# A change to a kernel

A Trainium2 kernel in raw Bass. Each change is traced through the code before it is run; then its result is given, and at the end why.

## The inputs

From the reference program:

~~~python
kernel_name = 'mk_gnn_preln_d4_gnn_r32_6caad2'
~~~

The reference program's inputs, by name, type and shape:

~~~text
x: float32 [50000, 128]
src: int32 [50000]
dst: int32 [50000]
edge_attr_64: float32 [50000, 64]
edge_attr_8: float32 [50000, 8]
edge_type_8: int32 [50000]
edge_weight: float32 [50000]
L0_gnn_ln1_g: float32 [128]
L0_gnn_ln1_b: float32 [128]
L0_gnn_W1: float32 [8, 128, 128]
L0_gnn_root1: float32 [128, 128]
L0_gnn_b1: float32 [128]
L0_gnn_ln2_g: float32 [128]
L0_gnn_ln2_b: float32 [128]
L0_gnn_W2: float32 [8, 128, 128]
L0_gnn_root2: float32 [128, 128]
L0_gnn_b2: float32 [128]
L1_gnn_Wq: float32 [128, 128]
L1_gnn_bq: float32 [128]
L1_gnn_Wk: float32 [128, 128]
L1_gnn_bk: float32 [128]
L1_gnn_Wv: float32 [128, 128]
L1_gnn_bv: float32 [128]
L1_gnn_Wo: float32 [128, 128]
L1_gnn_bo: float32 [128]
L1_gnn_edge_bias: float32 [8, 8]
L1_gnn_W1: float32 [128, 128]
L1_gnn_b1: float32 [128]
L1_gnn_W2: float32 [128, 128]
L1_gnn_b2: float32 [128]
L1_gnn_g1: float32 [128]
L1_gnn_be1: float32 [128]
L1_gnn_g2: float32 [128]
L1_gnn_be2: float32 [128]
L2_gnn_W_msg1: float32 [128, 192]
L2_gnn_Wih1: float32 [384, 128]
L2_gnn_Whh1: float32 [384, 128]
L2_gnn_bih1: float32 [384]
L2_gnn_bhh1: float32 [384]
L2_gnn_W_msg2: float32 [128, 192]
L2_gnn_Wih2: float32 [384, 128]
L2_gnn_Whh2: float32 [384, 128]
L2_gnn_bih2: float32 [384]
L2_gnn_bhh2: float32 [384]
L3_gnn_W0: float32 [128, 128]
L3_gnn_gru_w_ih: float32 [384, 128]
L3_gnn_gru_w_hh: float32 [384, 128]
L3_gnn_gru_b_ih: float32 [384]
L3_gnn_gru_b_hh: float32 [384]
L3_gnn_lin_w: float32 [128, 128]
L3_gnn_lin_b: float32 [128]
~~~

## The kernel

This version passes the check below. Parts that the changes do not touch are left out, as marked.

~~~python
from contextlib import ExitStack
import concourse.bass as bass
from concourse import mybir
P = 128
D = 128
RELATIONS = 8
HEADS = 8
HEAD_DIM = D // HEADS
EDGE_DIM = 64
B = 4
SLOTS = 4
EPS = 1e-5
# ... lines 13 to 23 left out
class At:
    def __init__(self, turn, slot):
        self.turn, self.s = turn, slot
        self.b = turn * SLOTS + slot
    def back(self, k):
        s = (self.s - k) % SLOTS
        return At(self.turn + (self.s - k - s) // SLOTS, s)
    def has(self, k):
        return not isinstance(self.turn, int) or self.b >= k
# ... lines 33 to 37 left out
    def did(self, step):
        assert self.steps[self.at_step % len(self.steps)] == step, (step, self.at_step)
        self.at_step += 1
        return self.sem, 1
    def after(self, at, step):
        return self.sem, at.b * len(self.steps) + (self.steps.index(step) + 1)
class Moves:
    def __init__(self, nc, name, n):
        self.sems, self.n = [nc.alloc_semaphore(f"{name}{s}") for s in range(SLOTS)], n
    def did(self, at):
        return self.sems[at.s], 16
    def after(self, at):
        return self.sems[at.s], (at.turn + 1) * (16 * self.n)
# ... lines 51 to 53 left out
def batches(eng, turns, *stages):
    lags = max(lag for _, lag in stages)
    peeled = 2 if lags <= SLOTS else 3
    def each(at):
        for stage, lag in stages:
            if at.has(lag) and not (isinstance(at.turn, int) and at.b - lag >= SLOTS * turns):
                stage(at.back(lag))
    for b in range(peeled * SLOTS):
        each(At(b // SLOTS, b % SLOTS))
    with eng.Fori(peeled, turns) as turn:
        for slot in range(SLOTS):
            each(At(turn, slot))
    for b in range(SLOTS * turns, SLOTS * turns + lags):
        each(At(b // SLOTS, b % SLOTS))
# ... lines 68 to 98 left out
        self.T, self.turns = T, T // (SLOTS * B)
# ... lines 100 to 108 left out
        self.before = sb("before", [P, P])
# ... lines 110 to 121 left out
def sort_edges(nc, g, src, dst, edge_type, edge_weight, edge_attr_8, edge_attr_64, records, embedding):
    T = g.T
    with Pass(nc, "sort") as w:
# ... lines 125 to 134 left out
        free = [w.sb(f"free{k}", [P, T]) for k in range(2)]
# ... lines 136 to 178 left out
        def one_hots(dve, digit_ready, steps, pe_used):
            def stage(at):
                dve.wait_ge(*digit_ready.after(at, "digit"))
                if at.has(SLOTS):
                    dve.wait_ge(*pe_used(at.back(SLOTS)))
                for j in range(B):
                    dve.tensor_scalar(one_hi[at.s][:, j, :], iota[:, 0:P], digit[at.s][:, j, 0:1], None, ALU.is_equal)
                    last = dve.tensor_scalar(one_lo[at.s][:, j, :], iota[:, 0:T], digit[at.s][:, j, 1:2], None,
                                             ALU.is_equal)
                last.then_inc(*steps.did("one_hots"))
            return stage
        act_c = w.steps("act_c", "digit")
        dve_c = w.steps("dve_c", "one_hots")
        pe_c = w.steps("pe_c", "counted")
        zeroed, scanned, offset = w.sem("zeroed"), w.sem("scanned"), w.sem("offset")
        with nc.Block() as block:
            @block.scalar
            def _(act):
                def stage(at):
                    if at.has(SLOTS):
                        act.wait_ge(*dve_c.after(at.back(SLOTS), "one_hots"))
# ... lines 200 to 202 left out
            def _(dve):
                batches(dve, g.turns, (one_hots(dve, act_c, dve_c, lambda at: pe_c.after(at, "counted")), 0))
# ... lines 205 to 214 left out
                dve.scalar_tensor_tensor(free[0][:, :], dst_f[:, :], 1.0, count[:, :], ALU.add, ALU.subtract).then_inc(scanned, 1)
# ... lines 216 to 222 left out
            def _(pe):
                pe.matmul(total[:, :], zeros16[:, 0:P], zeros16[:, 0:T], start=True, stop=False,
                          skip_group_check=True).then_inc(zeroed, 1)
                def stage(at):
                    pe.wait_ge(*dve_c.after(at, "one_hots"))
                    for j in range(B):
                        last = pe.matmul(total[:, :], one_hi[at.s][:, j, :], one_lo[at.s][:, j, :],
                                         start=False, stop=False, skip_group_check=True)
                    last.then_inc(*pe_c.did("counted"))
                batches(pe, g.turns, (stage, 0))
                pe.matmul(total[:, :], zeros16[:, 0:P], zeros16[:, 0:T], start=False, stop=True,
                          skip_group_check=True).then_inc(zeroed, 1)
                pe.wait_ge(scanned, 3)
                pe.matmul(total[:, 0:1], g.before[:, :], upto[:, T - 1:T], start=True, stop=True).then_inc(offset, 1)
        hi_t, hi_t16 = w.slots("hi_t", [P, B, P]), w.slots("hi_t16", [P, B, P], F16)
        pairs16 = w.slots("pairs16", [P, B, P], F16)
        row = w.slots("row", [P, B, RECORD])
        place, place_i = w.slots("place", [P, B]), w.slots("place_i", [P, B], I32)
        junk = w.sb("junk", [P, T])
        hi_ps = w.ps("hi_ps", [P, B, P], F16)
        same_ps = w.ps("same_ps", [P, B, P])
        more_ps = [w.ps(f"more_ps{k}", [P, T]) for k in range(2)]
        at_ps = [w.ps(f"at_ps{k}", [P, T]) for k in range(2)]
        act_d, act_r, act_t = w.steps("act_d", "digit"), w.steps("act_r", "row"), w.steps("act_t", "hi_t16", "hi_t")
        dve_a = w.steps("dve_a", "one_hots")
        dve_p = w.steps("dve_p", "pairs")
        dve_f = w.steps("dve_f", *[f"free{j}" for j in range(B)])
        dve_r = w.steps("dve_r", *[f"place{j}" for j in range(B)], "place_i")
        pe_t, pe_s = w.steps("pe_t", "hi_ps"), w.steps("pe_s", "same_ps")
        pe_r = w.steps("pe_r", *[f"{x}{j}" for j in range(B) for x in ("more", "at")])
        got, stored = w.moves("got", 1), w.moves("stored", B)
        gate = w.sem("gate")
        embed = Embed(w, g, *embedding)
        with nc.Block() as block:
            @block.sync
            def _(sp):
                embed.affine.load(sp)
                def load(at):
                    if at.has(SLOTS):
                        sp.wait_ge(*stored.after(at.back(SLOTS)))
                    sp.dma_start(row[at.s][:, :, FIELDS:RECORD],
                                 columns_of(edge_attr_64, T)[:, at.columns(), :]).then_inc(*got.did(at))
                batches(sp, g.turns, *embed.stages(sp, embed.sp), (load, 1))
                for stores in embed.stores:
                    stores.all_of(sp, g.turns)
            @block.scalar
            def _(act):
                def copy_digit(at):
                    if at.has(SLOTS):
                        act.wait_ge(*dve_a.after(at.back(SLOTS), "one_hots"))
                    act.copy(digit[at.s][:, :, :], digits[:, at.columns(), :]).then_inc(*act_d.did("digit"))
                def copy_hi(at):
                    act.wait_ge(*pe_t.after(at, "hi_ps"))
                    if at.has(SLOTS):
                        act.wait_ge(*pe_r.after(at.back(SLOTS), f"at{B - 1}"))
                    act.copy(hi_t16[at.s][:, :, :], hi_ps[:, :, :]).then_inc(*act_t.did("hi_t16"))
                    act.copy(hi_t[at.s][:, :, :], hi_ps[:, :, :]).then_inc(*act_t.did("hi_t"))
                def copy_row(at):
                    if at.has(SLOTS):
                        act.wait_ge(*stored.after(at.back(SLOTS)))
                    act.copy(row[at.s][:, :, 0:FIELDS], g.record[:, at.columns(), :]).then_inc(*act_r.did("row"))
                batches(act, g.turns, (copy_digit, 0), (copy_hi, 1), (copy_row, 2), *embed.stages(act, embed.act))
            @block.vector
            def _(dve):
                def pairs(at):
                    dve.wait_ge(*pe_s.after(at, "same_ps"))
                    if at.has(SLOTS):
                        dve.wait_ge(*pe_r.after(at.back(SLOTS), f"at{B - 1}"))
                    dve.tensor_tensor(pairs16[at.s][:, :, :], same_ps[:, :, :],
                                      g.before[:, :].unsqueeze(1).to_broadcast([P, B, P]),
                                      ALU.mult).then_inc(*dve_p.did("pairs"))
                def find(at, j):
                    dve.wait_ge(*pe_r.after(at, f"at{j}"))
                    if j:
                        dve.wait_ge(*dve_r.after(at, f"place{j - 1}"))
                    dve.tensor_tensor_reduce(out=junk[:, :], in0=at_ps[j % 2][:, :], in1=one_lo[at.s][:, j, :],
                                             scale=1.0, scalar=0.0, op0=ALU.mult, op1=ALU.add,
                                             accum_out=place[at.s][:, j:j + 1]).then_inc(*dve_r.did(f"place{j}"))
                    if j == B - 1:
                        if at.has(SLOTS):
# ... lines 303 to 328 stand in the diff
                def turn(at):
                    pe.wait_ge(*dve_a.after(at, "one_hots"))
                    if at.has(1):
                        pe.wait_ge(*act_t.after(at.back(1), "hi_t"))
                    for j in range(B):
                        last = pe.transpose(hi_ps[:, j, :], one_hi[at.s][:, j, :], ident16[:, :])
                    last.then_inc(*pe_t.did("hi_ps"))
                def same(at):
                    pe.wait_ge(*act_t.after(at, "hi_t16"))
                    if at.has(1):
                        pe.wait_ge(*dve_p.after(at.back(1), "pairs"))
                    for j in range(B):
                        last = pe.matmul(same_ps[:, j, :], hi_t16[at.s][:, j, :], hi_t16[at.s][:, j, :],
                                         start=True, stop=True)
                    last.then_inc(*pe_s.did("same_ps"))
                def lookup(at):
                    pe.wait_ge(*act_t.after(at, "hi_t"))
                    pe.wait_ge(*dve_p.after(at, "pairs"))
                    for j in range(B):
                        if j >= 2:
                            pe.wait_ge(*dve_f.after(at, f"free{j - 2}"))
                        elif at.has(1):
                            pe.wait_ge(*dve_f.after(at.back(1), f"free{j + B - 2}"))
                        pe.matmul(more_ps[j % 2][:, :], one_hi[at.s][:, j, :], one_lo[at.s][:, j, :],
                                  start=True, stop=True).then_inc(*pe_r.did(f"more{j}"))
                        if j:
                            pe.wait_ge(*dve_f.after(at, f"free{j - 1}"))
                        elif at.has(1):
                            pe.wait_ge(*dve_f.after(at.back(1), f"free{B - 1}"))
                        if j >= 2:
                            pe.wait_ge(*dve_r.after(at, f"place{j - 2}"))
                        elif at.has(1):
                            pe.wait_ge(*dve_r.after(at.back(1), f"place{j + B - 2}"))
                        pe.matmul(at_ps[j % 2][:, :], hi_t[at.s][:, j, :], free[j % 2][:, :], start=True, stop=False)
                        pe.matmul(at_ps[j % 2][:, :], pairs16[at.s][:, j, :], one_lo[at.s][:, j, :],
                                  start=False, stop=True).then_inc(*pe_r.did(f"at{j}"))
                batches(pe, g.turns, (turn, 0), (same, 1), (lookup, 2))
            @block.gpsimd
            def _(pool):
                def scatter(at):
                    pool.wait_ge(*act_r.after(at, "row"))
                    pool.wait_ge(*got.after(at))
                    pool.wait_ge(*dve_r.after(at, "place_i"))
                    pool.sem_inc(gate, 1)
                    for j in range(B):
                        pool.indirect_dma_start(
                            out=records[:, :], out_offset=bass.IndirectOffsetOnAxis(ap=place_i[at.s][:, j:j + 1], axis=0),
                            in_=row[at.s][:, j, :], in_offset=None).then_inc(*stored.did(at))
                batches(pool, g.turns, *embed.stages(pool, embed.pool), (scatter, 3))
                stored.all_of(pool, g.turns)
def read_order(nc, g, records):
    T = g.T
    with Pass(nc, "order") as w:
        loaded, chain, ready, spread = (w.sem(n) for n in ("loaded", "chain", "ready", "spread"))
        spare, other = w.sb("spare", [P, T]), w.sb("other", [P, T])
        place_i = w.sb("place_i", [P, 1], I32)
        place = w.sb("place", [P, 1])
        number = w.sb("number", [P, 1])
        diag = [w.sb(f"diag{k}", [P, P]) for k in range(2)]
        mask = w.sb("mask", [P, P])
        after = w.sb("after", [P, P])
        first_ps, last_ps = w.ps("first_ps", [P, P]), w.ps("last_ps", [P, P])
        with nc.Block() as block:
            @block.sync
            def _(sp):
                sp.dma_start(g.record[:, :, :], columns_of(records, T)[:, :, 0:FIELDS]).then_inc(loaded, 16)
            @block.gpsimd
            def _(pool):
                pool.iota(place_i[:, :], pattern=[[1, 1]], base=-1, channel_multiplier=T).then_inc(ready, 1)
                pool.affine_select(out=after[:, :], in_=g.ones[:, :], pattern=[[-1, P]], compare_op=ALU.is_gt,
                                   fill=0.0, base=0, channel_multiplier=1).then_inc(ready, 1)
            @block.tensor
            def _(pe):
                pe.wait_ge(spread, 1)
                pe.matmul(first_ps[:, :], g.ones[:, :], diag[0][:, :], start=True, stop=True)
                pe.matmul(last_ps[:, :], g.ones[:, :], diag[1][:, :], start=True, stop=True).then_inc(spread, 1)
            @block.vector
            def _(dve):
                n = 0
                def then(ins):
                    nonlocal n
                    n += 1
                    ins.then_inc(chain, 1)
                    dve.wait_ge(chain, n)
                dve.wait_ge(loaded, 16)
                dve.wait_ge(ready, 2)
                target = g.record[:, :, DST]
                first, last = g.record[:, 0, DST:DST + 1], g.record[:, T - 1, DST:DST + 1]
                then(dve.tensor_copy(g.src[:, :], g.record[:, :, SRC]))
                then(dve.tensor_copy(g.dst[:, :], target))
                then(dve.memset(g.record[:, 0, SAME:SAME + 1], 0.0))
                then(dve.tensor_tensor(g.record[:, 1:T, SAME], g.record[:, 1:T, DST], g.record[:, 0:T - 1, DST],
                                       ALU.is_equal))
                then(dve.tensor_scalar(g.far_flag[:, :], g.record[:, :, SAME], 1.0, FAR, ALU.subtract, ALU.mult))
                then(dve.tensor_copy(g.far_flag_back[:, 0:T - 1], g.far_flag[:, 1:T]))
                then(dve.memset(g.far_flag_back[:, T - 1:T], -FAR))
                then(dve.tensor_scalar(spare[:, :], target, first, None, ALU.is_equal))
                then(dve.tensor_scalar(other[:, :], target, last, None, ALU.is_equal))
                then(dve.tensor_reduce(number[:, :], spare[:, :], AX.X, ALU.add))
                then(dve.tensor_scalar(g.in_first[:, :], spare[:, :], 1.0, FAR, ALU.subtract, ALU.mult))
                then(dve.tensor_scalar(g.in_last[:, :], other[:, :], 1.0, FAR, ALU.subtract, ALU.mult))
                then(dve.tensor_copy(place[:, :], place_i[:, :]))
                then(dve.tensor_tensor(g.first_end[:, :], place[:, :], number[:, :], ALU.add))
                then(dve.tensor_scalar(diag[0][:, :], g.ident[:, :], first, None, ALU.mult))
                dve.tensor_scalar(diag[1][:, :], g.ident[:, :], last, None, ALU.mult).then_inc(spread, 1)
                dve.wait_ge(spread, 2)
                then(dve.scalar_tensor_tensor(g.carries[:, :], first_ps[:, :], last, g.before[:, :],
                                              ALU.is_equal, ALU.mult))
                then(dve.scalar_tensor_tensor(mask[:, :], last_ps[:, :], first, after[:, :], ALU.is_equal, ALU.mult))
                then(dve.tensor_scalar(g.far_before[:, :], mask[:, :], 1.0, FAR, ALU.subtract, ALU.mult))
                then(dve.scalar_tensor_tensor(mask[:, :], first_ps[:, :], last, g.before[:, :], ALU.is_equal, ALU.mult))
                then(dve.tensor_scalar(g.far_after[:, :], mask[:, :], 1.0, FAR, ALU.subtract, ALU.mult))
def gatherer(pool, w, g, gate, gathered, free_after, *sources):
    copied = w.steps("numbers", *[f"numbers{k}" for k in range(len(sources))])
    numbers = [w.slots(f"numbers{k}_", [P, B], I32) for k in range(len(sources))]
    def stage(at):
        if at.has(SLOTS):
            pool.wait_ge(*gathered.after(at.back(SLOTS)))
            for wait in free_after(at.back(SLOTS)):
                pool.wait_ge(*wait)
# ... lines 449 to 511 left out
def relational_sums(nc, name, g, table, weights, sums_table):
    T = g.T
    groups = ((2, 5), (5, RELATIONS))
    with Pass(nc, name) as w:
# ... lines 516 to 538 left out
        with nc.Block() as block:
# ... lines 540 to 558 left out
            def _(pe):
                def turn(at):
# ... lines 561 to 566 left out
                def products(at):
                    pe.wait_ge(loaded, 16)
                    pe.wait_ge(*act_t.after(at, "rows_t"))
                    for c in (0, 2):
# ... lines 571 to 576 left out
                        for h, (a, b) in enumerate(groups):
# ... lines 578 to 580 left out
                            elif at.has(1):
# ... lines 582 to 586 left out
                batches(pe, g.turns, (turn, 0), (products, 1))
# ... lines 588 to 744 left out
        forth, back = w.sb("forth", [P, T]), w.sb("back", [P, T])
# ... lines 746 to 799 left out
class Norm:
    def __init__(self, w, name, factors=None):
        self.factors = factors
        self.stats = w.slots(f"{name}_stats", [P, B, 6])
        self.moments = w.slots(f"{name}_moments", [P, B, 2])
        self.variance = w.slots(f"{name}_variance", [P, B])
        self.scale = w.slots(f"{name}_scale", [P, B])
        self.shift = w.slots(f"{name}_shift", [P, B])
        self.minus_half = w.sb(f"{name}_minus_half", [P, B])
        self.gate, self.set = w.sem(f"{name}_gate"), w.sem(f"{name}_set")
        self.measured = w.steps(f"{name}_measured", "stats", "moments", "variance")
        self.rooted = w.steps(f"{name}_rooted", "scale")
        self.shifted = w.steps(f"{name}_shifted", *(["shift"] if factors is None else ["factor", "shift"]))
# ... lines 813 to 818 left out
    def aggregate(self, dve, at):
        dve.wait_ge(*self.measured.after(at, "stats"))
        dve.sem_inc(self.gate, 1)
        for j in range(B):
            last = dve.bn_aggr(self.moments[at.s][:, j, :], self.stats[at.s][:, j, :])
        last.then_inc(*self.measured.did("moments"))
    def add_eps(self, dve, at):
        dve.wait_ge(*self.measured.after(at, "moments"))
        if at.has(SLOTS):
            dve.wait_ge(*self.rooted.after(at.back(SLOTS), "scale"))
        dve.tensor_scalar(self.variance[at.s][:, :], self.moments[at.s][:, :, 1], EPS, None,
# ... lines 830 to 842 left out
    def make_shift(self, dve, at, shift_used):
# ... lines 844 to 850 left out
        dve.scalar_tensor_tensor(self.shift[at.s][:, :], self.moments[at.s][:, :, 0], -1.0, self.scale[at.s][:, :],
                                 ALU.mult, ALU.mult).then_inc(*self.shifted.did("shift"))
    def relu(self, act, at, out, rows):
        act.wait_ge(*self.shifted.after(at, "shift"))
        for j in range(B):
            last = act.activation(out[:, j, :], rows[:, j, :], ACT.Relu, bias=self.shift[at.s][:, j:j + 1],
                                  scale=self.scale[at.s][:, j:j + 1])
        return last
class Affine:
# ... lines 860 to 868 left out
    def scale(self, act, at, out, rows):
        act.wait_ge(*self.norm.shifted.after(at, "shift"))
        for j in range(B):
            last = act.activation(out[:, j, :], rows[:, j, :], ACT.Identity, bias=self.norm.shift[at.s][:, j:j + 1],
# ... lines 873 to 923 left out
class Embed:
    def __init__(self, w, g, x, gain, offset, x_plus_h, table):
# ... lines 926 to 944 left out
        def moments(dve, at):
            dve.wait_ge(*got.after(at))
            first.take_moments(dve, at, rows[at.s])
        def shift(dve, at):
# ... lines 949 to 956 left out
        def shift_again(dve, at):
            second.make_shift(dve, at, lambda a: affine.scaled.after(a, "scaled"))
        def apply(dve, at):
# ... lines 960 to 978 left out
        self.dve = (apply, 4), (shift_again, 3), (shift, 1), (add, 2), (moments, 0)
        self.act = (gelu, 4), (relu, 1), (scale, 3)
        self.pool = (root_again, 2), (root, 0)
    def stages(self, eng, which):
        return [(lambda at, stage=stage: stage(eng, at), lag) for stage, lag in which]
def between(nc, g, sums_table, table, root, bias, gain, offset, out_table):
    T = g.T
    with Pass(nc, "between") as w:
# ... lines 987 to 996 left out
        pe_r = w.steps("pe_r", "root_ps")
        act_t, act_o = w.steps("act_t", "rows_t"), w.steps("act_o", "out")
        dve_c = w.steps("dve", "conv")
        with nc.Block() as block:
# ... lines 1001 to 1021 left out
            def _(pe):
                def turn(at):
# ... lines 1024 to 1027 left out
                def product(at):
# ... lines 1029 to 1033 left out
                    rows_times(pe, root_ps[at.s % 2], rows_t[at.s], weight[:, :], added).then_inc(*pe_r.did("root_ps"))
                batches(pe, g.turns, (turn, 0), (product, 1))
            @block.scalar
            def _(act):
                def copy(at):
                    act.wait_ge(*pe_s.after(at, "t_ps"))
                    if at.has(SLOTS):
                        act.wait_ge(*pe_r.after(at.back(SLOTS), "root_ps"))
# ... lines 1042 to 1051 left out
            def _(dve):
# ... lines 1053 to 1055 left out
                def add(at):
                    dve.wait_ge(*pe_r.after(at, "root_ps"))
# ... lines 1058 to 1064 left out
                def shift(at):
                    norm.make_shift(dve, at, lambda a: affine.scaled.after(a, "scaled"))
                def apply(at):
                    affine.apply_gain(dve, at, inner[at.s])
                    affine.apply_offset(dve, at, inner[at.s])
                batches(dve, g.turns, (apply, 5), (shift, 4), (add, 1))
def project(nc, g, sums_table, table, root, bias, x_plus_h, w_qkv, b_qkv, x_table, h_table, q_table, kv_table):
    T = g.T
    with Pass(nc, "project") as w:
# ... lines 1074 to 1085 left out
        pe_t, pe_r, pe_h = w.steps("pe_t", "t_ps"), w.steps("pe_r", "root_ps"), w.steps("pe_h", "h_ps")
# ... lines 1087 to 1090 left out
        with nc.Block() as block:
# ... lines 1092 to 1124 left out
            def _(pe):
                def turn(at):
# ... lines 1127 to 1130 left out
                def product(at):
# ... lines 1132 to 1136 left out
                    rows_times(pe, root_ps[at.s % 2], rows_t[at.s], weight[:, :], added).then_inc(*pe_r.did("root_ps"))
# ... lines 1138 to 1149 left out
                batches(pe, g.turns, (turn, 0), (product, 1), (turn_h, 5), (heads, 6))
            @block.scalar
            def _(act):
                def copy(at):
                    act.wait_ge(*pe_t.after(at, "t_ps"))
                    if at.has(SLOTS):
                        act.wait_ge(*pe_r.after(at.back(SLOTS), "root_ps"))
# ... lines 1157 to 1169 left out
            def _(dve):
# ... lines 1171 to 1173 left out
                def add(at):
                    dve.wait_ge(*pe_r.after(at, "root_ps"))
# ... lines 1176 to 1187 left out
                def shift(at):
# ... lines 1189 to 1196 left out
                batches(dve, g.turns, (evacuate, 7), (shift, 4), (add, 1))
# ... lines 1198 to 1390 left out
def gated_unit(nc, name, g, sums_table, width, edge_sums, h_table, w_msg_t, w_ih_t, w_hh_t, b_ih, b_hh, out_table,
# ... lines 1392 to 1394 left out
    with Pass(nc, name) as w:
# ... lines 1396 to 1423 left out
        with nc.Block() as block:
# ... lines 1425 to 1465 left out
            def _(pool):
                free = lambda at: [pe_t.after(at, "e_ps")] + ([stored_e.after(at)] if first else [])
                gather = gatherer(pool, w, g, gate, gathered, free, (sums_table, g.end, sums, 0, width))
# ... lines 1469 to 1474 left out
            def _(pe):
                def turn(at):
# ... lines 1477 to 1520 left out
                batches(pe, g.turns, (turn, 0), (message, 1), (gates, 2))
# ... lines 1522 to 1554 left out
            def _(dve):
# ... lines 1556 to 1598 left out
                def shift(at):
# ... lines 1600 to 1602 left out
                else:
                    batches(dve, g.turns, (copy, 0), (shift, 6), (mix, 4), (add_x, 4), (gated, 2))
# ... lines 1605 to 1664 left out
def finish(nc, g, sums_table, rows_table, x_table, weight, inverse_root, lin_w_t, lin_b, out):
    T = g.T
    with Pass(nc, "finish") as w:
# ... lines 1668 to 1678 left out
        with nc.Block() as block:
# ... lines 1680 to 1701 left out
            def _(pe):
                def turn(at):
# ... lines 1704 to 1721 left out
                batches(pe, g.turns, (times_lin, 2), (times_weight, 1), (turn, 0))
# ... lines 1723 to 1759 left out
def graph_layers(nc, a, T, out):
    rows = P * T
    def table(name, width, more=0):
        return nc.dram_tensor(name, (rows + more, width), F32, kind="Internal").ap()
# ... lines 1764 to 1831 left out
~~~

## The check

Each version is built for the chip and then run in the instruction-level simulator with its race detector on. The run must end, and the outputs must be finite and agree with the reference within bounds. A version can fail by a data race, a semaphore race, a deadlock, NaN or inf, wrong values, a read of memory that it has not written, or a refusal by the build. The simulator fills memory that was never written with NaN and refuses most reads of bytes that still belong to an earlier tile.

## Change 1, to the kernel above

~~~diff
--- before.py
+++ after.py
@@ -303,26 +303,28 @@
                             dve.wait_ge(*stored.after(at.back(SLOTS)))
                         dve.wait_ge(*dve_r.after(at, f"place{B - 1}"))
                         dve.tensor_copy(place_i[at.s][:, :], place[at.s][:, :]).then_inc(*dve_r.did("place_i"))
-                def places(at):
-                    for j in range(B):
-                        dve.wait_ge(*pe_r.after(at, f"more{j}"))
-                        if j:
-                            dve.wait_ge(*dve_f.after(at, f"free{j - 1}"))
-                            dve.wait_ge(*pe_r.after(at, f"at{j - 1}"))
-                        elif at.has(1):
-                            dve.wait_ge(*dve_f.after(at.back(1), f"free{B - 1}"))
-                            dve.wait_ge(*pe_r.after(at.back(1), f"at{B - 1}"))
-                        dve.tensor_tensor(free[(j + 1) % 2][:, :], more_ps[j % 2][:, :], free[j % 2][:, :],
-                                          ALU.add).then_inc(*dve_f.did(f"free{j}"))
-                        if j:
-                            find(at, j - 1)
-                        elif at.has(1):
-                            find(at.back(1), B - 1)
+                def column(at, j):
+                    dve.wait_ge(*pe_r.after(at, f"more{j}"))
+                    if j:
+                        dve.wait_ge(*dve_f.after(at, f"free{j - 1}"))
+                        dve.wait_ge(*pe_r.after(at, f"at{j - 1}"))
+                    elif at.has(1):
+                        dve.wait_ge(*dve_f.after(at.back(1), f"free{B - 1}"))
+                        dve.wait_ge(*pe_r.after(at.back(1), f"at{B - 1}"))
+                    dve.tensor_tensor(free[(j + 1) % 2][:, :], more_ps[j % 2][:, :], free[j % 2][:, :],
+                                      ALU.add).then_inc(*dve_f.did(f"free{j}"))
+                    if j:
+                        find(at, j - 1)
+                    elif at.has(1):
+                        find(at.back(1), B - 1)
                 for norm in embed.norms:
                     norm.prepare(dve)
                 dve.wait_ge(embed.affine.loaded, 2 * 16)
-                batches(dve, g.turns, (one_hots(dve, act_d, dve_a, lambda at: dve_r.after(at, f"place{B - 1}")), 0),
-                        *embed.stages(dve, embed.dve), (pairs, 1), (places, 2))
+                apply, shift_again, shift, add, moments = embed.stages(dve, embed.dve)
+                columns = [(lambda at, j=j: column(at, j), 2) for j in range(B)]
+                batches(dve, g.turns, columns[0],
+                        (one_hots(dve, act_d, dve_a, lambda at: dve_r.after(at, f"place{B - 1}")), 0),
+                        shift_again, shift, columns[1], apply, columns[2], add, columns[3], moments, (pairs, 1))
                 find(At(g.turns - 1, SLOTS - 1), B - 1)
             @block.tensor
             def _(pe):
~~~

### Trace

1. The diff, in order.
   - `places(at)`, a loop over j of four columns, becomes `column(at, j)`, the body for one j. It touches `free[0..1]`, `more_ps[0..1]`, `at_ps[0..1]` and `one_lo` (through `find`), `junk`, `place`, `place_i`, and semaphores `pe_r`, `dve_f`, `dve_r`, `stored`.
   - `embed.stages(dve, embed.dve)` is unpacked into `apply, shift_again, shift, add, moments`.
   - `columns` holds four stages of lag 2, each with its own `j=j`.
   - The Vector `batches` order changes from one_hots(0), apply(4), shift_again(3), shift(1), add(2), moments(0), pairs(1), places(2) to column0(2), one_hots(0), shift_again(3), shift(1), column1(2), apply(4), column2(2), add(2), column3(2), moments(0), pairs(1).
   - The closing `find(At(g.turns - 1, SLOTS - 1), B - 1)` and all streams of the other engines are unchanged.

2. Unpacking. `self.dve = (apply, 4), (shift_again, 3), (shift, 1), (add, 2), (moments, 0)` gives five pairs in exactly the order of the five names. `stages` returns `(lambda, lag)` pairs, so each name is a valid stage. Each column lambda takes one `at` and binds `j=j`, and `batches` calls `stage(at.back(lag))`. The bindings are sound.

3. Builder assertions in `did`. `dve_f` must go free0, free1, free2, free3. In an iteration the columns come in that order. `dve_r` must go place0, place1, place2, place3, place_i. Column1 calls `find(at, 0)`, column2 `find(at, 1)`, column3 `find(at, 2)`, and the next batch's column0 calls `find(at.back(1), 3)`, which also does place_i. For batch 0, `at.has(1)` is false and column0 runs no find. For the last batch the trailing `find` supplies place3 and place_i. The assertions hold, including in the tail.

4. Are any waits lost with the removed block? The removed waits are `more{j}`, `free{j-1}` with `at{j-1}`, and for j = 0 `free3` with `at3` of the previous batch. All five reappear in `column`. The write to `free[(j + 1) % 2]` therefore still follows the PE's read of that buffer. No memory access gains a weaker guard here.

5. Trip b = 0 on the Vector engine. Columns have lag 2 and are skipped because `at.has(2)` is false. one_hots(0) runs and leaves `dve_a` = 1, then moments(0). On the PE, `batches(pe, g.turns, (turn, 0), (same, 1), (lookup, 2))` issues turn(0), which waits for `dve_a` >= 1 and proceeds to `pe_t` = 1.

6. Trip b = 1. Vector: one_hots(1) leaves `dve_a` = 2, then shift(0), moments(1), pairs(0). The PE issues turn(1), waiting for `dve_a` >= 2 and `act_t` hi_t of batch 0 (value 2), which ACT's `copy_hi` of lag 1 supplies. Then same(0) gives `pe_s` = 1, and pairs(0) gives `dve_p` = 1. The relative order of these Vector stages is the earlier one, so nothing new arises.

7. Trip b = 2 on the Vector engine. The first stage is now column0 with `at.back(2)` = batch 0. Its first line is `dve.wait_ge(*pe_r.after(at, f"more{j}"))`. `pe_r` has eight steps, so the wait is for `pe_r` >= 0 * 8 + 1 = 1. Only after this can one_hots(2) issue and bring `dve_a` to 3, since both sit on one in-order instruction stream; the Trainium skill's PSUM and TensorE pages describe that queue as strict FIFO.

8. Who raises `pe_r` to 1? The only `did("more0")` is in `lookup`. At b = 2 the PE's stages are turn(2), same(1), lookup(0), in that order. Could lookup(0) have been issued earlier? Its lag is 2, and `at.has(2)` is false for b = 0 and b = 1, so b = 2 is its first trip.

9. What does turn(2) need? `pe.wait_ge(*dve_a.after(at, "one_hots"))` with b = 2 and one step is `dve_a` >= 2 * 1 + 1 = 3. After trip 1 `dve_a` stands at 2. The third increment comes from one_hots(2), which stands behind column0(0) on the Vector engine. So:
   - Vector waits in column0(0) for `pe_r` >= 1;
   - `pe_r` >= 1 requires PE lookup(0), which is behind turn(2);
   - turn(2) waits for `dve_a` >= 3;
   - `dve_a` = 3 requires one_hots(2), behind column0(0).
   This is a closed cycle.

10. Can something break it? A different `dve_a` producer would do so. `dve_a` is passed as `steps` only to the one `one_hots` of this block; the counting block uses `dve_c`. Can the PE pass over the wait? The Trainium skill's TensorE page allows only a pull-ahead of LDWEIGHTS, with MATMULs kept in program order, and a sequencer wait is in the instruction stream before lookup's instructions, so no matmul of lookup(0) can complete and raise `pe_r`. The old order had one_hots(2) first in trip 2 and places(0) last, so turn(2) could pass before the Vector engine waited for more0.

11. Does the peeled loop avoid this? The peel covers b = 0 to 7 when the largest lag is 4, and b = 2 lies in it. No runtime value or loop register is involved. With any T for which the peel exists, the cycle appears at b = 2, before the Fori.

12. Remaining moves. shift_again(b-3) ahead of apply(b-4): the printed shift_again waits through `affine.scaled` on `at.back(SLOTS)`, far older than the apply. Bodies of `Embed` and `Affine` are partly left out, so further ordering of those stages is not established. column3(b-2) ahead of pairs(b-1): same(b-1) precedes lookup(b-2) on the PE and needs only pairs(b-2), done in the previous trip. lookup(b-2) needs pairs(b-2) too, also done. These placements make no second cycle. one_hots(b) needs place3 of b-4, done in column0 of trip b-1, also harmless.

13. Could a race be met earlier? Trips 0 and 1 contain no column, and the retained Vector stages there keep their order, so no new access precedes the stall. No buffer was added, hence no space or operand refusal follows.

14. Weighing. The cycle Vector column0(0), PE lookup(0), PE turn(2), Vector one_hots(2) holds on every schedule and is met in the third trip of the third block of the sort pass. The forecast is a deadlock.

Verdict before the run: it deadlocks (chance of passing: 2 in 100).

### Result

The version deadlocked.

~~~text
DeadlockException: Deadlock detected!
simulate(): machine quiescent with 28 timeline(s) still parked — deadlock:
  core 0 I-1129: parked on SemWait { wait: SyncWait { sync_type: semaphore, id: 119, ant_name: Some("sort_pe_r"), wait_mode: sem_ge_imm, wait_value: Some(1), wait_reg: None }, receive_overhead_ns: 7 }
  core 0 I-2318: parked on SemWait { wait: SyncWait { sync_type: semaphore, id: 113, ant_name: Some("sort_dve_a"), wait_mode: sem_ge_imm, wait_value: Some(3), wait_reg: None }, receive_overhead_ns: 12 }
  core 0 I-2903: parked on SemWait { wait: SyncWait { sync_type: semaphore, id: 136, ant_name: Some("sort_second_measured"), wait_mode: sem_ge_imm, wait_value: Some(3), wait_reg: None }, receive_overhead_ns: 35 }
[cut]
~~~

## Trying a fix

Step 9 found it: `sort_pe_r` >= 1 is column 0 of batch 0 awaiting `more0`; `sort_dve_a` >= 3 is `turn` of batch 2. `sort_second_measured` >= 3 likely follows from unreached `add`; the rest is cut. `one_hots` must precede `columns[0]`; the interleaving can stay.

~~~diff
--- before.py
+++ after.py
@@ -323,7 +323,8 @@
                 apply, shift_again, shift, add, moments = embed.stages(dve, embed.dve)
                 columns = [(lambda at, j=j: column(at, j), 2) for j in range(B)]
-                batches(dve, g.turns, columns[0],
+                batches(dve, g.turns,
                         (one_hots(dve, act_d, dve_a, lambda at: dve_r.after(at, f"place{B - 1}")), 0),
-                        shift_again, shift, columns[1], apply, columns[2], add, columns[3], moments, (pairs, 1))
+                        columns[0], shift_again, shift, columns[1], apply, columns[2], add, columns[3], moments,
+                        (pairs, 1))
                 find(At(g.turns - 1, SLOTS - 1), B - 1)
             @block.tensor
~~~

With `one_hots` first, `turn` of batch b passes before column 0 of b-2 waits for `more0`. Its own wait, `place3` of b-4, was met in column 0 of trip b-1. `same` and `lookup` need only pairs of b-2, made one trip earlier. No count or buffer changes. The remaining risk is `shift_again` now preceding `apply`, whose bodies are partly left out; they work on different slots, so a hidden fault seems unlikely. Chance of passing: 90 in 100.

The patched version passed the check.

The pass confirms that the cycle is cured without extra waits; the patched version was not run on a chip. Only column 0 ahead of `one_hots` is given up. "`one_hots` must precede `columns[0]`" holds only while `turn` stands ahead of `lookup` in TensorE's order. `one_hots` also waits for `digit`, and "need only pairs of b-2" is false: `same` waits for `hi_t16`, `lookup` for `hi_t`, `dve_f` and `dve_r`. Nor must `turn` pass before column 0 waits: it can pass while column 0 waits, because `one_hots` is already ahead of that wait. The lags 3 and 4 do give `shift_again` and `apply` different slots; that they share nothing else, and the `add` link, rest on left-out lines.

## Why change 1 failed

The deciding rule comes from the code: each engine meets its waits in program order, so a cycle through two streams never opens. Before the change `one_hots` stood first in each Vector trip, so the increment that `turn` needs stood ahead of that trip's column waits. The Trainium skill's page on debugging hangs lists unsatisfiable semaphore waits as a kernel-level cause, so a chip would hang too (not run).

The trace in hindsight. The forecast of a deadlock was right, and steps 7 to 9 decided it. Step 12 is false where it says same(b-1) "needs only pairs(b-2)": `same` also waits for `act_t.after(at, "hi_t16")`, for batch 1 the value 1 * 2 + 1 = 3. ACT raises it after turn(1) of the previous trip, so no cycle follows. Step 12 also rests on left-out lines where it puts the `affine.scaled` wait on `at.back(SLOTS)`; the print shows only a lambda passed to `make_shift`. The patched version keeps the new Vector order except for the place of `one_hots`, which settles for the check the doubts about the other moved stages.

To carry over. When a stage that consumes another engine's result is moved ahead of the stage that feeds that engine, write the stage orders of all engines involved, beginning with the first trip in which the lagged stage runs, and check that no chain of waits leads back to an increment standing behind the wait it began with.
